# A change to a kernel

A Trainium2 kernel in raw Bass. Each change is traced through the code before it is run; then its result is given, and at the end why.

## The inputs

The reference program's inputs, by name, type and shape:

~~~text
x: float32 [64, 64, 16, 16]
L0_conv_gamma1: float32 [64]
L0_conv_beta1: float32 [64]
L0_conv_w1: float32 [64, 64, 3, 3]
L0_conv_gamma2: float32 [64]
L0_conv_beta2: float32 [64]
L0_conv_w2: float32 [64, 64, 3, 3]
L0_conv_pat: int32 [3, 3]
L0_ffn_router_w: float32 [8, 64]
L0_ffn_w1: float32 [8, 682, 64]
L0_ffn_w2: float32 [8, 64, 682]
L0_ffn_w3: float32 [8, 682, 64]
~~~

## The kernel

This version passes the check below. Parts that the changes do not touch are left out, as marked.

~~~python
from contextlib import ExitStack
import concourse.bass as bass
from concourse import mybir
ALU = mybir.AluOpType
ACT = mybir.ActivationFunctionType
AX = mybir.AxisListType
F32 = mybir.dt.float32
F32R = mybir.dt.float32r
BF16 = mybir.dt.bfloat16
I32 = mybir.dt.int32
ROUND = 1.5 * 2.0 ** 23
LEVELS = 15.0
NOT_CHOSEN = -1e30
def conv_moe_kernel(nc, x, gamma1, beta1, w1, gamma2, beta2, w2, pat, router_w, ew1, ew2, ew3, out):
    N, C, H, W = x.shape
    E, HID, _ = ew1.shape
    HW = H * W
    HALF = N // 2
    S = 512
    IMG = S // HW
    NS = HALF * HW // S
    G = S // 128
    GH = 2 * G
    NP = NS // 2
    GP = 2 * GH
    TOK = N * HW
    TAPS = 9
    ROW = C + 2
    T = 512
    TH = T // 2
    REG = TOK + T
# ... lines 32 to 47 stand in the diff
    xv = x.rearrange("(h p i) c a b -> h p c i (a b)", h=2, i=2 * IMG)
    outv = out.rearrange("(h p i) c a b -> h p c i (a b)", h=2, i=2 * IMG)
    xs = nc.dram_tensor("expert_rows", [E * REG + TH, ROW], F32).ap()
    yout = nc.dram_tensor("result_rows", [2 * TOK, C], F32).ap()
    wsc = nc.dram_tensor("expert_w13", [E * 128, WST], F32).ap()
    w2sc = nc.dram_tensor("expert_w2", [E * 128, KT * C], F32).ap()
    with ExitStack() as ctx:
        def sb(name, shape, dt=F32):
            return ctx.enter_context(nc.sbuf_tensor(name, shape, dt))
        def sem(name):
            return ctx.enter_context(nc.semaphore(name))
        bank = [ctx.enter_context(nc.psum_tensor(f"bank{i}", [128, 512], F32)) for i in range(8)]
        ident = sb("ident", [128, 128])
        same_half = sb("same_half", [128, 128])
        pair = sb("pair", [128, 128])
        half_col = sb("half_col", [128, 2])
        fold = sb("fold", [128, C])
        before = sb("before", [128, 128], BF16)
        ident_bf = sb("ident_bf", [128, 128], BF16)
        ones_bf = sb("ones_bf", [128, 128], BF16)
        centre = sb("centre_half", [128, 128])
        first_pref = sb("first_pref", [128, GP, E])
# ... lines 70 to 76 stand in the diff
        xb = sb("x_all", [128, NS * S])
        yb = sb("y_and_rows", [128, NS * GH * ROW])
        rows_all = yb[:, :].rearrange("p (s g r) -> p s g r", s=NS, g=GH)
        cb = sb("conv1_all", [128, NS * S])
# ... lines 81 to 97 left out
        sq = sb("squares", [128, 2, S])
# ... lines 99 to 114 left out
        mm = sb("route_pref", [128, GP])
# ... lines 116 to 118 left out
        base = sb("base", [128, E])
# ... lines 120 to 123 left out
        tm = sb("tile_map_work", [128, 8, LV, E])
        run = sb("tile_map_sums", [128, 2, 2 * LV * E])
        th = sb("half_map_work", [128, 6, E])
        tcol = sb("tile_map_col", [128, 5])
# ... lines 128 to 143 stand in the diff
            n = 1
            for d in shape:
                n *= d
            v = cb[:, free[0]:free[0] + n]
            free[0] += n
            assert free[0] <= NS * S
            if len(shape) == 1:
                return v
            names = "abc"[:len(shape)]
# ... lines 153 to 167 stand in the diff
        gb_in = sem("gamma_beta_in")
        const_p = sem("const_pool")
# ... lines 170 to 179 left out
        y_rdy = sem("y_ready")
        x_res = sem("x_plus_y_done")
# ... lines 182 to 195 left out
        aff_rdy = sem("affine_ready")
# ... lines 197 to 216 left out
        w_in = sem("w13_in")
        w2_in = sem("w2_in")
        wt_ps = sem("w_turned")
        wt_sb = sem("w_stacked")
        w_out = sem("w_out")
        ex_rdy = sem("exp_ready")
        ex_go = sem("exp_go")
        dummy_out = sem("dummy_out")
# ... lines 225 to 231 stand in the diff
        split_rdy = sem("split_ready")
        xt_rdy = sem("xT_ready")
        xt_sb = sem("xT_copied")
        h1_rdy = sem("h1_ready")
        h3_rdy = sem("h3_ready")
        silu_rdy = sem("silu_ready")
        mul_rdy = sem("hidden_ready")
        w2_rdy = sem("w2_done")
        y_sb = sem("y_copied")
        ro_rdy = sem("rows_out_ready")
        yr_sb = sem("y_rows_ready")
        y_out = [sem(f"y_scatter{v}") for v in range(4)]
# ... lines 244 to 252 left out
        def wait_apart(eng, sem_, value):
            eng.wait_ge(sem_, value)
            eng.sem_inc(passed, 1)
        def stripe(t, s):
            return t[:, bass.ds(s * S, S)]
# ... lines 258 to 278 left out
        def tiles(eng, tile):
            for v in range(4):
                tile(v, v, (0, 0, 0), first=v == 0)
            with eng.Fori(1, NF // 4 - 1) as four:
                for v in range(4):
                    tile(4 * four + v, v, (0, 0, 0))
            tile(NF - 4, 0, (0, 0, 0))
            tile(NF - 3, 1, (0, 0, 0))
            tile(NF - 2, 2, (0, 0, 1))
            tile(NF - 1, 3, (0, 1, 1))
            with eng.Fori(NF // 4, NT // 4 - 1) as four:
                for v in range(4):
                    tile(4 * four + v, v, (1, 1, 1))
            tile(NT - 4, 0, (1, 1, 1))
            tile(NT - 3, 1, (1, 1, 1))
            tile(NT - 2, 2, (1, 1, 1), last=2)
# ... lines 295 to 302 stand in the diff
        wmt_ps, wma_ps = bank[5][0:2, 0:C], bank[5][0:C, C:C + 2]
        sqs = [sq[:, :, :], cb[:, 0:2 * S].rearrange("p (u n) -> p u n", u=2)]
        rT_ps, lg_ps, pos_ps = bank[2:4], bank[4][:, 0:GP * E], bank[5][:, 0:(GP + 1) * E]
        fin_ps = [bank[0:2], bank[2:4]]
# ... lines 307 to 311 left out
        def _(sp):
            for p in range(NP):
                if p >= 2:
                    sp.wait_ge(x_in[p % 2], 32 * (p // 2))
# ... lines 316 to 318 left out
                if p == 1:
                    for k, w in enumerate((w1, w2)):
                        sp.dma_start(wc[:, k, :], w.rearrange("o i a b -> o (i a b)")).then_inc(small_in, 16)
                    sp.dma_start(pati[:], pat.rearrange("a b -> (a b)").partition_broadcast(C)).then_inc(small_in, 16)
                    sp.dma_start(rw[:], router_w).then_inc(small_in, 16)
# ... lines 324 to 327 left out
            sp.wait_ge(const_v, 1)
            sp.dma_start(xs[DUMMY:DUMMY + TH, :].rearrange("(p g) c -> p g c", g=2),
                         pad_rows[:]).then_inc(dummy_out, 16)
            def weights_in(e):
                for k, w in enumerate((ew1, ew3)):
                    we = w.rearrange("e h c -> e (h c)")
# ... lines 334 to 347 stand in the diff
            with sp.Fori(0, E - 1) as e:
                sp.wait_ge(wt_ps, 3 * e + 2)
                weights_in(e + 1)
                sp.wait_ge(wt_sb, 3 * e + 3)
                weights2_in(e + 1)
                weights_out(e)
            sp.wait_ge(wt_sb, 3 * E)
# ... lines 355 to 361 stand in the diff
            def load_rows(j, u, two=0):
                sp.wait_ge(split_rdy, j + 1)
                n = T >> two
                for i in range(1 + two):
                    at = tmap[0:1, two, bass.ds(2 * j - 2 * NF + i if two else j, 1)]
                    src = sp.value_load(at, min_val=0, max_val=DUMMY if two else DUMMY - T)
                    sp.dma_start(xrow[u][:, 2 * i:2 * i + n // 128, :],
                                 xs[bass.ds(src, n), :].rearrange("(p g) c -> p g c", g=n // 128)
                                 ).then_inc(xr_in[i][u], 16)
            def load_weights(j, u, two=0, first=False):
                for i in range(1 + two):
                    at = tmap[0:1, 2 + two, bass.ds(2 * j - 2 * NF + i if two else j, 1)]
                    exp = sp.value_load(at, min_val=0, max_val=(E - 1) * 128)
# ... lines 375 to 408 stand in the diff
                for k in range(2):
                    sp.dma_start(yk[k][p].rearrange("q (i n) -> q i n", i=2),
                                 yout[p * 4 * S + k * TOK:(p + 1) * 4 * S + k * TOK, :]
                                 .rearrange("(i q g) c -> q i (g c)", i=2, g=GH)).then_inc(yk_in[p], 16)
            for p in range(NP):
                sp.wait_ge(o_rdy, 2 * p + 6)
# ... lines 415 to 417 left out
            sp.wait_ge(o_out, 32 * NP)
        @block.gpsimd
        def _(pool):
# ... lines 421 to 425 left out
            made(nc.gpsimd.affine_select(out=ident[:], in_=ident[:], compare_op=ALU.not_equal, fill=1.0,
                                         base=0, pattern=[[-1, 128]], channel_multiplier=1))
            made(nc.gpsimd.tensor_copy(ident_bf[:], ident[:]))
            made(nc.gpsimd.memset(before[:], 1.0))
            made(nc.gpsimd.affine_select(out=before[:], in_=before[:], compare_op=ALU.is_gt, fill=0.0,
                                         base=0, pattern=[[1, 128]], channel_multiplier=-1))
            iota = lambda t, pattern, base, cm: made(nc.gpsimd.iota(t, pattern=pattern, base=base,
                   channel_multiplier=cm, allow_small_or_imprecise_dtypes=True))
            iota(first_pref[:], [[0, GP], [-1, E]], E, 0)
# ... lines 435 to 441 stand in the diff
            for t in (chosen, rwt, wblk, *qpad):
                ins = nc.gpsimd.memset(t[:], 0.0)
# ... lines 444 to 456 stand in the diff
                if i % (2 * GH) == 0:
# ... lines 458 to 460 left out
                nc.gpsimd.indirect_dma_start(
                    xs, bass.IndirectOffsetOnAxis(ap=slot_all[:, s, k * GH + g:k * GH + g + 1], axis=0),
# ... lines 463 to 494 stand in the diff
                y = yk[1][p].rearrange("p (g c) -> p g c", g=GP)
                nc.gpsimd.tensor_tensor(y, y, gate_of(1, p), ALU.mult).then_inc(g2_rdy, 1)
        @block.scalar
        def _(act):
            act.sem_inc(c1_rdy, 2)
            act.sem_inc(x1_kept, 2)
            act.sem_inc(y_sb, 1)
            act.wait_ge(small_in, 16 * NSMALL)
            nc.scalar.activation(wc[:], wc[:], ACT.Tanh).then_inc(th_rdy, 1)
            def square(p):
                v = p % 2
                for u in range(2):
# ... lines 507 to 511 left out
                    nc.scalar.activation(stripe(yb, s), cen_ps[v][u][:], ACT.Copy).then_inc(y_cen, 1)
# ... lines 513 to 536 left out
            def blocks(k):
# ... lines 538 to 540 left out
                nc.scalar.activation(wblk[64:128, k, :, 64:128], turned[64:128], ACT.Copy).then_inc(wb_rdy, 1)
# ... lines 542 to 552 left out
            def affine(l, s, u):
                act.wait_ge(qp_rdy, s + l * NS + 1)
                nc.scalar.activation(qt[u][:], stripe(cb if l else yb, s), ACT.Relu,
                                     bias=aff[:, l, 1:2], scale=aff[:, l, 0:1]).then_inc(q_rdy, 1)
            def keep_conv1(s, u):
                act.wait_ge(cv_rdy, s + 3)
                nc.scalar.activation(stripe(cb, s), conv_ps[u][:], ACT.Copy).then_inc(c1_rdy, 1)
            act.wait_ge(bva_rdy, 1)
            nc.scalar.activation(bt[:, 0, 1:2], bt[:, 0, 0:1], ACT.Sqrt).then_inc(bsd_rdy, 1)
            act.wait_ge(aff_rdy, 1)
# ... lines 563 to 565 left out
            act.wait_ge(aff_rdy, 2)
            def squares(p):
                for u in range(2):
                    s = 2 * p + u
                    act.wait_ge(x1_rdy, s + 3)
                    nc.scalar.activation(stripe(xb, s), x1[u][:], ACT.Copy).then_inc(x1_kept, 1)
                for u in range(2):
                    act.wait_ge(rT_rdy, 2 * p + u + 1)
                    nc.scalar.activation(sq[:, u, :], rT_ps[u][:], ACT.Square).then_inc(rs_rdy, 1)
            def route(p, first=False, last=0):
                act.wait_ge(rsd_rdy, 2 * p + 1)
                nc.scalar.activation(st[:, 1, :], st[:, 0, :], ACT.Sqrt).then_inc(rsd_rdy, 1)
                if not last:
# ... lines 579 to 595 stand in the diff
                nc.scalar.activation(w2s[0:HR, HT, :], w_bank(2)[0:HR, HT * C:KT * C],
                                     ACT.Copy).then_inc(wt_sb, 1)
                if last != 1:
# ... lines 599 to 604 left out
            nc.scalar.activation(lg[:], lg[:], ACT.Exp).then_inc(ex_rdy, 1)
            nc.scalar.activation(top2[:], top2[:], ACT.Exp).then_inc(ex_rdy, 1)
            nc.scalar.activation(silu_first[:], half_col[:, 0:1], ACT.Silu)
            def silu(j, k):
                act.wait_ge(h1_rdy, KT * j + k + 1)
                if k < HT:
                    nc.scalar.activation(sbuf[k % 3][:], h1_ps[k % 3][:], ACT.Silu).then_inc(silu_rdy, 1)
                else:
                    nc.scalar.activation(sbuf[k % 3][0:HR, 0:TH], h1_ps[k % 3][0:HR, 0:TH], ACT.Silu)
                    act.wait_ge(h3_rdy, KT * j + k + 1)
                    nc.scalar.activation(sbuf[k % 3][0:HR, TH:T], h3_ps[k % 3][0:HR, TH:T],
# ... lines 616 to 626 stand in the diff
                    copy_y(j - 1, 1 - u)
                for k in range(KT):
                    silu(j, k)
                if last != 1:
                    copy_xT(j + 1, 1 - u)
# ... lines 632 to 643 left out
        def _(dve):
            class Chain:
                base = 0
                def begin(self, n=0, per=0):
                    self.at, self.k, self.per = n, 0, per
                    return self
                def __call__(self, ins, *between):
# ... lines 651 to 654 left out
                    dve.wait_ge(self.sem, self.base + self.at * self.per + self.k)
                def end(self):
# ... lines 657 to 666 left out
            dve.sem_inc(mul_rdy, 3)
# ... lines 668 to 689 left out
            V.tensor_reduce(wmax[:], wc[:], AX.X, ALU.max, apply_absolute_value=True).then_inc(wm_rdy, 1)
# ... lines 691 to 696 left out
            V.tensor_copy(wmax_spread[:], wmax_row[:].broadcast_to([2, C])).then_inc(wmr_rdy, 1)
# ... lines 698 to 709 left out
            def spread(p):
# ... lines 711 to 714 left out
                V.tensor_copy(wide[:], st[:, 2, :].unsqueeze(2).broadcast_to([128, GP, C])).then_inc(rstd_rdy, 1)
                c.end()
            def norm(p, u):
# ... lines 718 to 720 left out
                V.tensor_tensor(stripe(yb, s), stripe(yb, s), bc_ps[u][:], ALU.mult).then_inc(y_rdy, 1)
            def stats0(p):
                for u in range(2):
                    s = 2 * p + u
                    dve.wait_ge(y_rdy, s + 2)
                    V.bn_stats(bn[:, 0, s, :], stripe(yb, s)).then_inc(st_rdy, 1)
# ... lines 727 to 740 left out
            dve.wait_ge(st_rdy, NS)
# ... lines 742 to 745 left out
            V.tensor_copy(rwt[64:128, E:2 * E], bank[7][64:128, 0:E]).then_inc(rwt_rdy, 1)
            def batch_norm(l, of):
# ... lines 748 to 767 left out
                V.scalar_tensor_tensor(aff[:, l, 1:2], gb[:, 2 * l + 1:2 * l + 2], LEVELS, t[:, 3:4],
                                       ALU.mult, ALU.subtract).then_inc(aff_rdy, 1)
            q_chain = chain("vector_quant")
            def quant_round(l, s, u):
                dve.wait_ge(q_rdy, s + l * NS + 1)
                V.tensor_scalar(qt[u][:], qt[u][:], LEVELS, ROUND, ALU.min, ALU.add).then_inc(q_chain.sem, 1)
            def quant_pad(l, s, u):
                dve.wait_ge(q_chain.sem, s + l * NS + 1)
                dve.wait_ge(cv_rdy, s + l * NS + 1)
# ... lines 777 to 790 left out
            pipelined(dve, lambda s, u: quantise(0, s, u),
                      lambda s, u: None if isinstance(s, int) and s == 0 else stats1(s - 1, 1 - u), NS)
            stats1(NS - 1, 1)
            batch_norm(1, 1.0 / (LEVELS * LEVELS))
            r_chain = chain("vector_route")
# ... lines 796 to 802 stand in the diff
                                       ALU.mult, ALU.add).then_inc(x1_rdy, 1)
            def of_pair(t, p):
                v = t[:, bass.ds(2 * p, 2)]
# ... lines 806 to 864 left out
            V.memset(mm[:], 0.0).then_inc(ex_go, 1)
# ... lines 866 to 875 stand in the diff
            one(V.tensor_copy(begin[:, 1:LV, :], cum[:, 0:LV - 1, :]))
            one(V.tensor_tensor(tiles_of, cum, begin, ALU.subtract))
            Z = LV * E
# ... lines 879 to 903 left out
            V.tensor_copy(twide[:, 0, :], tcol[:, 2:3].broadcast_to([128, 128])).then_inc(map_rdy, 1)
            dve.wait_ge(mapT_rdy, 1)
            V.tensor_scalar(expert_of[:, 0, :], bank[5][:, 128:256], -1.0, float(E), ALU.mult, ALU.add)
            V.tensor_copy(tmap[:, 0, :], bank[5][0:1, 0:128])
            V.tensor_scalar(tmap[:, 2, :], bank[5][0:1, 128:256], 128.0, None, ALU.mult).then_inc(tmap_rdy, 1)
            rest, first, nh, ah, inh, less = (th[:, k] for k in range(6))
            one(V.tensor_scalar(first, tmp[:, LV - 1, :], float(NF), 0.0, ALU.add, ALU.max))
            one(V.tensor_tensor(first, first, tiles_of[:, LV - 1, :], ALU.min))
            one(V.scalar_tensor_tensor(first, first, float(T), begin[:, LV - 1, :], ALU.mult, ALU.add))
            one(V.tensor_tensor(rest, cnt[:, LV - 1, :], first, ALU.subtract))
            one(V.tensor_scalar(nh, rest, TH / 2 - 0.5, 1.0 / TH, ALU.add, ALU.mult))
            one(V.tensor_scalar(nh, nh, ROUND, -ROUND, ALU.add, ALU.add))
            less_before(less, nh)
            place(ah, inh, less, nh, first, TH, region[:, 0, :], expert_no[:, 0, :], 1)
            one(V.tensor_scalar(tcol[:, 4:5], tcol[:, 4:5], -float(DUMMY), float(DUMMY), ALU.mult, ALU.add))
            V.tensor_tensor(tcol[:, 1:2], tcol[:, 1:2], tcol[:, 4:5], ALU.add)
            V.tensor_copy(twide[:, 1, :], tcol[:, 3:4].broadcast_to([128, 128])).then_inc(map_rdy, 1)
# ... lines 921 to 923 left out
            V.tensor_scalar(tmap[:, 3, :], bank[5][0:1, 384:512], 128.0, None, ALU.mult).then_inc(tmap_rdy, 1)
            d_chain = chain("vector_split")
            def split(j, u, two=0):
                c = d_chain.begin(j, 1)
                dve.wait_ge(xr_in[0][u], (j - u) * 8 + 16)
                if two:
# ... lines 930 to 936 stand in the diff
                    ins = V.tensor_scalar(second[u][:, n * i:n * i + n], xrow[u][:, n * i:n * i + n, C + 1],
                                          expert_of[:, two, at], float(TOK), ALU.not_equal, ALU.mult)
# ... lines 939 to 945 stand in the diff
                dve.wait_ge(silu_rdy, n + 1)
                dve.wait_ge(h3_rdy, n + 1)
                dve.wait_ge(w2_rdy, KT // 2 * j + k // 2)
                if k < HT:
                    V.tensor_tensor(hbuf[k], sbuf[k % 3], h3_ps[k % 3][:], ALU.mult).then_inc(mul_rdy, 1)
                else:
                    V.tensor_tensor(hbuf[k][0:HR, 0:TH], sbuf[k % 3][0:HR, 0:TH],
# ... lines 953 to 977 stand in the diff
            one(V.reciprocal(g0, gsum[:]))
# ... lines 979 to 984 left out
            def add(p):
                for u in range(2):
                    s = 2 * p + u
                    dve.wait_ge(fin_rdy, s + 9)
                    V.tensor_tensor(stripe(xb, s), stripe(xb, s), fin_ps[p % 2][u][:], ALU.add).then_inc(o_rdy, 1)
# ... lines 990 to 997 left out
        def _(pe):
            mm = nc.tensor.matmul
# ... lines 1000 to 1006 left out
            def centred(p):
                for u in range(2):
# ... lines 1009 to 1012 left out
                    mm(cen_ps[p % 2][u][:], centre[:], stripe(xb, s), start=True, stop=True).then_inc(cen_rdy, 1)
# ... lines 1014 to 1020 left out
            def spread(p):
                pe.wait_ge(rstd_rdy, p + 1)
                for u in range(2):
                    if p >= 1:
                        pe.wait_ge(y_rdy, 2 * p + u)
# ... lines 1026 to 1033 left out
            mm(wmt_ps, wmax[:], ident[0:C, 0:C], start=True, stop=True).then_inc(wmt_rdy, 1)
            var(0)
            pe.wait_ge(wmr_rdy, 1)
            mm(wma_ps, wmax_spread[:], ident[0:2, 0:2], start=True, stop=True).then_inc(wma_rdy, 1)
# ... lines 1038 to 1053 left out
            nc.tensor.transpose(bank[7][:, 0:E], rwc[:].rearrange("e d c -> e (d c)"), ident[0:E, 0:E]).then_inc(rT2, 1)
            def pair_up(l):
                pe.wait_ge(agg_rdy, l + 1)
                mm(bank[6][:, 0:2], pair[:], mv2[:, l, :], start=True, stop=True).then_inc(pr_rdy, 1)
            def conv(l, s, u):
                pe.wait_ge(qp_rdy, s + l * NS + 3)
# ... lines 1060 to 1072 left out
            def turn_rows(p):
# ... lines 1074 to 1080 left out
                for u in range(2):
                    for g in range(G):
                        ins = mm(lg_ps[:, 16 * (G * u + g):16 * (G * u + g) + 16], x1[u][:, 128 * g:128 * g + 128],
                                 rwt[:], start=True, stop=True)
                ins.then_inc(lg_rdy, 1)
            def conv_pair(p):
# ... lines 1087 to 1093 stand in the diff
                    ins = nc.tensor.transpose(w_bank(t // 4)[:, 128 * (t % 4):128 * (t % 4) + 128], wr[:, t, :, :].rearrange("p k c -> p (k c)"), ident[:])
# ... lines 1095 to 1102 stand in the diff
                w2v = wr2[:, 0:HT * 128].rearrange("c (p t) -> c t p", t=HT)
                for t in range(HT):
                    nc.tensor.transpose(w_bank(2)[:, C * t:C * t + C], w2v[:, t, :], ident[0:C, 0:C])
                nc.tensor.transpose(w_bank(2)[0:HR, C * HT:C * KT], wr2[:, HT * 128:HID],
                                    ident[0:C, 0:C]).then_inc(wt_ps, 1)
# ... lines 1108 to 1124 left out
            for i in range(2):
                pe.wait_ge(map_rdy, i + 1)
# ... lines 1127 to 1139 stand in the diff
                if k == 0:
                    pe.wait_ge(wt_in[0][u], (j - u) * 16 + 32)
                    if two:
                        pe.wait_ge(wt_in[1][u], (j - NF - u) * 16 + 32)
                    pe.wait_ge(xt_sb, j + 1)
                pe.wait_ge(mul_rdy, n + 1)
# ... lines 1146 to 1180 stand in the diff
                u = v % 2
                for k in range(KT):
                    up(j, u, k, two[0])
# ... lines 1184 to 1195 stand in the diff
                for u in range(2):
                    for g in range(G):
                        ins = nc.tensor.transpose(fin_ps[p % 2][u][:, 128 * g:128 * g + 128],
                                                  yk[0][p][:, S * u + 128 * g:S * u + 128 * g + 128], ident[:])
# ... lines 1200 to 1202 left out
def kernel(**inputs):
# ... lines 1204 to 1209 left out
    for name in _INS:
        a = np.ascontiguousarray(inputs[name])
        arrays[f"in_{name}"] = a
        args.append(nc.dram_tensor(f"in_{name}", a.shape, mb.dt.from_np(a.dtype), kind="ExternalInput").ap())
    shape = inputs['x'].shape
    args.append(nc.dram_tensor("out_0", shape, mb.dt.from_np(np.dtype("float32")), kind="ExternalOutput").ap())
# ... lines 1216 to 1218 left out
~~~

## The check

Each version is built for the chip and then run in the instruction-level simulator with its race detector on. The run must end, and the outputs must be finite and agree with the reference within bounds. A version can fail by a data race, a semaphore race, a deadlock, NaN or inf, wrong values, a read of memory that it has not written, or a refusal by the build. The simulator fills memory that was never written with NaN and refuses most reads of bytes that still belong to an earlier tile. The race detector takes semaphore waits and drains, with what follows from them, as order. Queue order serves between TensorE's matmuls and transposes, except in the row-tile case below; on another engine it does not order a compute instruction's write after an earlier compute instruction's read, whatever the distance. It also counts as data races, when nothing orders them, two engines on one PSUM bank and 32-partition quadrant, reads included; two matmuls from different row tiles of one tiling mode into one bank and quadrant; and two Pool instructions in which different Q7 cores both read or both write the same 16 partitions, the cores being counted from each operand's start partition. A wait on an engine's compute instruction covers its earlier compute instructions. Most reads of SBUF or PSUM bytes last written under another tensor's name are refused, padding included.

## Change 1, to the kernel above

~~~diff
--- before.py
+++ after.py
@@ -32,16 +32,16 @@
     DUMMY = E * REG
     SNAPS = tuple(range(4, NS + 1))
     FULL = [(2 * TOK * n // NS - E * (T - 1)) // T // 4 * 4 for n in SNAPS]
-    ROWS_AHEAD, ROWS_PER_TILE = 100, 3.2
+    ROWS_AHEAD, ROWS_PER_TILE = 110, 4.0
+    RING = 12
     NF = FULL[-1]
     NH = ((2 * TOK - NF * T) // TH + E - 1 + 1) // 2 * 2
     NT = NF + NH // 2
-    NPAD = E * (TH // 128)
     HT = HID // 128
     HR = HID - HT * 128
     KT = HT + 1
-    WST = KT * 128
     TAIL = HT * 128
+    WST = 2 * TAIL + 128
     TAIL3 = 64
     LV = len(SNAPS)
     assert NS == 16 and C == 64 and E == 8 and KT == 6 and HR <= 64 and NT % 4 == 0
@@ -70,7 +70,6 @@
         expert_no = sb("expert_no", [128, LV, E])
         region = sb("region", [128, LV, E])
         tile_no = sb("tile_no", [128, 1])
-        pad_off = sb("pad_off", [128, TH // 128, E])
         token0 = sb("token0", [128, GP])
         pad_rows = sb("pad_rows", [128, 2, ROW])
         silu_first = sb("silu_first", [128, 1])
@@ -128,16 +127,14 @@
         twide = sb("tile_map_wide", [128, 2, 128])
         expert_of = sb("tile_expert", [128, 2, 128])
         tmap = sb("tile_map", [1, 4, 128], I32)
-        padf = sb("pad_slot_f", [128, TH // 128, E])
-        padi = sb("pad_slot", [128, TH // 128, E], I32)
+        ends = sb("region_ends", [1, E], I32)
         wr = sb("w13_rows", [128, HT, 2, C])
-        wt = sb("w13_tail", [HR, 3, C])
+        wt = sb("w13_tail", [HR, 2, C])
         wr2 = sb("w2_rows", [C, HID])
-        wstk = sb("w13_stacked", [128, WST])
+        wstk = sb("w13_stacked", [128, TAIL + 128])
         w2s = sb("w2_stacked", [128, KT, C])
-        wbuf = [[sb(f"w13_{u}", [128, WST])[:, :] for u in range(2)]]
+        wbuf = [sb(f"w13_{u}", [128, WST]) for u in range(2)]
         w2buf = [[sb(f"w2_{u}", [128, KT, C])[:, :, :] for u in range(2)]]
-        wbuf.append([sb("w13_second", [128, WST])[:, :], wstk[:, :]])
         w2buf.append([yb[:, u * KT * C:(u + 1) * KT * C].rearrange("p (k c) -> p k c", k=KT) for u in range(2)])
         free = [0]
         def carve(*shape):
@@ -153,15 +150,14 @@
             return v.rearrange(f"p ({' '.join(names)}) -> p {' '.join(names)}",
                                **{names[i]: shape[i] for i in range(1, len(shape))})
         xrow = [carve(4, ROW) for u in range(2)]
-        hl = [carve(4, 2, C) for u in range(2)]
+        xpair = [carve(2, 2, C) for u in range(2)]
         sbuf = [carve(T) for u in range(3)]
         hbuf = [carve(T) for k in range(HT)] + [wide[:].rearrange("p g c -> p (g c)")[:, 0:T]]
         second = [carve(4) for u in range(2)]
-        ysb = [carve(T) for u in range(2)]
-        yrow = [carve(4, C) for v in range(4)]
+        ysb = [sb(f"y_turned{u}", [128, TH]) for u in range(2)]
+        yrow = [carve(4, C) for r in range(RING - 1)] + [sq[:, 0, 0:4 * C].rearrange("p (g c) -> p g c", g=4)]
         dest_all = sb("dest_all", [128, NT, 4], I32)
-        destc = [sb(f"dest_now{v}", [128, 4], I32) for v in range(4)]
-        xT = [sb(f"xT_{u}", [128, T]) for u in range(2)]
+        xT = [sb(f"xT_{u}", [128, TH]) for u in range(2)]
         yk = [[t[:, p * GP * C:(p + 1) * GP * C] for p in range(NP)] for t in (yb, cb)]
         x_in = [sem(f"x_in{u}") for u in range(2)]
         small_in = sem("small_in")
@@ -225,7 +221,7 @@
         map_rdy = sem("map_cols_ready")
         mapT_rdy = sem("map_turned")
         tmap_rdy = sem("tile_map_ready")
-        padi_rdy = sem("pad_slots_ready")
+        ends_rdy = sem("region_ends_ready")
         pad_out = sem("pad_out")
         xr_in = [[sem(f"{n}_rows_in{u}") for u in range(2)] for n in ("tile", "second")]
         wt_in = [[sem(f"{n}_w_in{u}") for u in range(2)] for n in ("tile", "second")]
@@ -295,8 +291,8 @@
             tile(NT - 1, 3, (1, 1, 1), last=1)
         conv_ps = [bank[0], bank[1]]
         w_bf = [bank[6 + k][:, 128:512].bitcast(BF16)[:, 0:TAPS * C] for k in range(2)]
-        h1_ps, h3_ps, y_ps = bank[0:3], bank[3:6], bank[6]
-        turn_ps = bank[7]
+        h1_ps, h3_ps = bank[0:3], bank[3:6]
+        y_ps, out_ps, turn_ps = bank[6][:, 0:TH], bank[6][:, TH:T], bank[7][:, 0:TH]
         def w_bank(b):
             return bank[6 + b % 2]
         cen_ps, bc_ps, var_ps = [bank[0:2], bank[2:4]], bank[4:6], bank[6:8]
@@ -334,14 +330,17 @@
                     sp.dma_start(wr[:, :, k, :],
                                  we[bass.ds(e, 1), 0:HT * 128 * C].rearrange("a (p t c) -> (a p) t c", p=128, t=HT)
                                  ).then_inc(w_in, 16)
-                    for i in ((0, 2), (1,))[k]:
-                        sp.dma_start(wt[:, i, :],
-                                     we[bass.ds(e, 1), HT * 128 * C:HID * C].rearrange("a (p n) -> (a p) n", p=HR)
-                                     ).then_inc(w_in, 16)
+                    sp.dma_start(wt[:, k, :],
+                                 we[bass.ds(e, 1), HT * 128 * C:HID * C].rearrange("a (p n) -> (a p) n", p=HR)
+                                 ).then_inc(w_in, 16)
             def weights2_in(e):
                 sp.dma_start(wr2[:], ew2[bass.ds(e, 1), :, :].rearrange("a c h -> (a c) h")).then_inc(w2_in, 16)
             def weights_out(e):
-                sp.dma_start(wsc[bass.ds(e * 128, 128), :], wstk[:]).then_inc(w_out, 16)
+                for h in range(2):
+                    to = wsc[bass.ds(e * 128 + C * h, C), :]
+                    sp.dma_start(to[:, 0:TAIL], wstk[0:C, 0:TAIL]).then_inc(w_out, 16)
+                    sp.dma_start(to[:, TAIL:2 * TAIL], wstk[C:2 * C, 0:TAIL]).then_inc(w_out, 16)
+                    sp.dma_start(to[:, 2 * TAIL:WST], wstk[0:C, TAIL:TAIL + 128]).then_inc(w_out, 16)
                 sp.dma_start(w2sc[bass.ds(e * 128, 128), :], w2s[:].rearrange("p k c -> p (k c)")).then_inc(w_out, 16)
             weights_in(0)
             weights2_in(0)
@@ -355,7 +354,7 @@
             weights_out(E - 1)
             sp.wait_ge(dummy_out, 16)
             sp.wait_ge(tmap_rdy, 1)
-            sp.wait_ge(w_out, 32 * E)
+            sp.wait_ge(w_out, 112 * E)
             def scattered(stripes):
                 for u in range(2):
                     sp.wait_ge(scat[u], 16 * 2 * GH * ((stripes + 1 - u) // 2))
@@ -375,34 +374,37 @@
                     if not first and i == 0:
                         sp.wait_ge(h1_rdy, KT * j - KT)
                         sp.wait_ge(h3_rdy, KT * j - KT)
-                    sp.dma_start(wbuf[i][u], wsc[bass.ds(exp, 128), :]).then_inc(wt_in[i][u], 16)
+                    if two:
+                        sp.dma_start(wbuf[u][C * i:C * i + C, :], wsc[bass.ds(exp + C * i, C), :]).then_inc(wt_in[i][u], 16)
+                    else:
+                        sp.dma_start(wbuf[u][:], wsc[bass.ds(exp, 128), :]).then_inc(wt_in[0][u], 16)
                     if not first and i == 0:
                         sp.wait_ge(w2_rdy, KT // 2 * j - KT // 2 + 2)
                     sp.dma_start(w2buf[i][u].rearrange("p k c -> p (k c)"), w2sc[bass.ds(exp, 128), :]
                                  ).then_inc(wt_in[i][u], 16)
+            def pad(e):
+                end = sp.value_load(ends[0:1, e:e + 1], min_val=0, max_val=DUMMY - TH)
+                sp.dma_start(xs[bass.ds(end, TH), :].rearrange("(p g) c -> p g c", g=2), pad_rows[:]).then_inc(pad_out, 16)
             scattered(SNAPS[0])
             for u in range(2):
                 load_rows(u, u)
                 load_weights(u, u, first=True)
-            for u in range(2):
-                load_rows(2 + u, u)
-            for j in range(2, NF - 2):
+            for j in range(2, NF):
+                if j in FULL:
+                    scattered(SNAPS[FULL.index(j) + 1])
+                load_rows(j, j % 2)
                 load_weights(j, j % 2)
-                if j + 2 in FULL:
-                    scattered(SNAPS[FULL.index(j + 2) + 1])
-                load_rows(j + 2, j % 2)
+                if j == 2:
+                    sp.wait_ge(ends_rdy, 1)
+                if j - 2 < E:
+                    pad(j - 2)
             sp.wait_ge(tmap_rdy, 2)
-            sp.wait_ge(pad_out, 16 * NPAD)
-            for u in range(2):
-                load_weights(NF - 2 + u, u)
-                load_rows(NF + u, u, two=1)
-            with sp.Fori(NF // 2, NT // 2 - 1) as pair_:
+            sp.wait_ge(pad_out, 16 * E)
+            with sp.Fori(NF // 2, NT // 2) as pair_:
                 j = 2 * pair_
                 for u in range(2):
+                    load_rows(j + u, u, two=1)
                     load_weights(j + u, u, two=1)
-                    load_rows(j + u + 2, u, two=1)
-            for u in range(2):
-                load_weights(NT - 2 + u, u, two=1)
             for v in range(4):
                 sp.wait_ge(y_out[v], 64 * (NT // 4))
             for p in range(NP):
@@ -435,7 +437,6 @@
             iota(expert_no[:], [[0, LV], [1, E]], 0, 0)
             iota(region[:], [[0, LV], [1, E]], 0, 0)
             iota(tile_no[:], [[0, 1]], 0, 1)
-            iota(pad_off[:], [[128, TH // 128], [0, E]], 0, 1)
             iota(token0[:], [[2 * S, 2], [1, GH]], 0, GH)
             made(nc.gpsimd.memset(ones_bf[:], 1.0))
             pool.sem_inc(const_p, 1)
@@ -444,13 +445,17 @@
             ins.then_inc(zero_p, 1)
             pool.wait_ge(small_in, 16 * NSMALL)
             made(nc.gpsimd.tensor_copy(patf[:], pati[:]))
+            def residual(s):
+                pool.wait_ge(y_rdy, s + 2)
+                nc.gpsimd.dma_start(stripe(xb, s), stripe(yb, s), accum_op=ALU.add).then_inc(x_res, 16)
+            for s in range(4):
+                residual(s)
             pool.wait_ge(wq_rdy, 4)
             wv = wc[:].rearrange("o k (i t) -> o (k i) t", t=TAPS)
             nc.gpsimd.tensor_tensor(wv, wv, patf[:].unsqueeze(1).broadcast_to([C, 2 * C, TAPS]),
                                     ALU.mult).then_inc(wmask_rdy, 1)
-            pool.wait_ge(aff_rdy, 1)
-            with pool.Fori(0, NS) as s:
-                nc.gpsimd.tensor_tensor(stripe(xb, s), stripe(xb, s), stripe(yb, s), ALU.add).then_inc(x_res, 1)
+            for s in range(4, NS):
+                residual(s)
             def scatter_row(i):
                 s, k, g = i // (2 * GH), i % (2 * GH) // GH, i % GH
                 u = s % 2
@@ -463,32 +468,21 @@
                     rows_all[:, s, g, :], None).then_inc(scat[u], 16)
             def scatter_y(j, v):
                 wait_apart(pool, yr_sb, j + 3)
+                if j >= 4:
+                    wait_apart(pool, y_out[v], 64 * (j // 4))
                 for g in range(4):
                     nc.gpsimd.indirect_dma_start(
-                        yout, bass.IndirectOffsetOnAxis(ap=destc[v][:, g:g + 1], axis=0),
-                        yrow[v][:, g, :], None, bounds_check=2 * TOK - 1, oob_is_err=False
+                        yout, bass.IndirectOffsetOnAxis(ap=dest_all[:, j, g:g + 1], axis=0),
+                        yrow[j % RING][:, g, :], None, bounds_check=2 * TOK - 1, oob_is_err=False
                     ).then_inc(y_out[v], 16)
-            def scatter_pad(i):
-                if i == 0:
-                    wait_apart(pool, padi_rdy, 1)
-                nc.gpsimd.indirect_dma_start(
-                    xs, bass.IndirectOffsetOnAxis(ap=padi_flat[:, i:i + 1], axis=0),
-                    pad_rows[:, 0, :], None).then_inc(pad_out, 16)
-            padi_flat = padi[:].rearrange("p i e -> p (i e)")
-            done, padded = 0, 0
-            for j in range(NF - 2):
+            done = 0
+            for j in range(NT):
                 upto = min(int(ROWS_AHEAD + ROWS_PER_TILE * j), 2 * GH * NS)
                 while done < upto:
                     scatter_row(done)
                     done += 1
-                for _ in range(4 if done == 2 * GH * NS else 0):
-                    if padded < NPAD:
-                        scatter_pad(padded)
-                        padded += 1
                 scatter_y(j, j % 4)
-            assert done == 2 * GH * NS and padded == NPAD
-            for j in range(NF - 2, NT):
-                scatter_y(j, j % 4)
+            assert done == 2 * GH * NS
             pool.wait_ge(gate_rdy, 1)
             for p in range(NP):
                 pool.wait_ge(yk_in[p], 32)
@@ -579,17 +573,14 @@
                     for u in range(2):
                         affine(1, 2 * p + 4 + u, u)
                 if not first:
-                    wait_apart(act, w_out, 32 * p)
+                    wait_apart(act, w_out, 112 * p)
                 act.wait_ge(wt_ps, 3 * p + 1)
                 nc.scalar.activation(wstk[:, 0:512], w_bank(0)[:], ACT.Copy).then_inc(wt_sb, 1)
                 act.wait_ge(wt_ps, 3 * p + 2)
                 nc.scalar.activation(wstk[:, 512:TAIL], w_bank(1)[:, 0:128], ACT.Copy)
-                for r, i in ((slice(0, C), 0), (slice(C, 2 * C), 1)):
-                    nc.scalar.activation(wstk[r, TAIL:TAIL + HR], w_bank(1)[r, 128 + 128 * i:128 + 128 * i + HR],
-                                         ACT.Copy)
-                    ins = nc.scalar.activation(wstk[r, TAIL + TAIL3:TAIL + TAIL3 + HR],
-                                               w_bank(1)[r, 256 - 128 * i:256 - 128 * i + HR], ACT.Copy)
-                ins.then_inc(wt_sb, 1)
+                nc.scalar.activation(wstk[0:C, TAIL:TAIL + 128].rearrange("p (k n) -> p k n", k=2)[:, :, 0:HR],
+                                     w_bank(1)[0:C, 128:128 + 2 * TAIL3].rearrange("p (k n) -> p k n", k=2)[:, :, 0:HR],
+                                     ACT.Copy).then_inc(wt_sb, 1)
                 act.wait_ge(wt_ps, 3 * p + 3)
                 nc.scalar.activation(w2s[:, 0:HT, :].rearrange("p k c -> p (k c)"), w_bank(2)[:, 0:HT * C],
                                      ACT.Copy)
@@ -616,11 +607,11 @@
                                          ACT.Silu).then_inc(silu_rdy, 1)
             def copy_xT(j, u):
                 act.wait_ge(xt_rdy, j + 1)
-                nc.scalar.activation(xT[u][:], turn_ps[:], ACT.Copy).then_inc(xt_sb, 1)
+                nc.scalar.activation(xT[u][:], turn_ps, ACT.Copy).then_inc(xt_sb, 1)
             def copy_y(j, u):
                 act.wait_ge(w2_rdy, KT // 2 * j + KT // 2 + 2)
                 act.wait_ge(ro_rdy, j + 1)
-                nc.scalar.activation(ysb[u], y_ps[:], ACT.Copy).then_inc(y_sb, 1)
+                nc.scalar.activation(ysb[u][:], y_ps, ACT.Copy).then_inc(y_sb, 1)
             def tile(j, v, two, first=False, last=0):
                 u = v % 2
                 if not first:
@@ -796,7 +787,7 @@
             def add_conv(p, u):
                 s = 2 * p + u
                 dve.wait_ge(cv_rdy, s + NS + 3)
-                dve.wait_ge(x_res, NS)
+                dve.wait_ge(x_res, 16 * NS)
                 dve.wait_ge(x1_kept, s + 1)
                 dve.wait_ge(lg_rdy, p + 1)
                 V.scalar_tensor_tensor(x1[u][:], conv_ps[u][:], 1.0 / (LEVELS * LEVELS), stripe(xb, s),
@@ -866,10 +857,8 @@
             tiles_of, begin, cnt, a, in_, tmp = (tm[:, k] for k in range(6))
             flat = lambda v: v.rearrange("p l e -> p (l e)")
             cum = tm[:, 6]
-            for n in range(TH // 128):
-                V.tensor_tensor(padf[:, n, :], pad_off[:, n, :], base[:], ALU.add)
             one(V.tensor_tensor(cnt, counts, region[:], ALU.subtract))
-            V.tensor_copy(padi[:], padf[:]).then_inc(padi_rdy, 1)
+            V.tensor_copy(ends[:], base[0:1, :]).then_inc(ends_rdy, 1)
             one(V.tensor_scalar(tmp, cnt, -(T / 2 - 0.5), 1.0 / T, ALU.add, ALU.mult))
             one(V.tensor_scalar(cum, tmp, ROUND, -ROUND, ALU.add, ALU.add))
             V.memset(begin[:, 0, :], 0.0)
@@ -930,7 +919,6 @@
                     dve.wait_ge(xr_in[1][u], (j - NF - u) * 8 + 16)
                 if not isinstance(j, int) or j >= 2:
                     dve.wait_ge(xt_rdy, j - 1)
-                xr = xrow[u][:, :, 0:C]
                 n = 4 >> two
                 for i in range(1 + two):
                     at = bass.ds(2 * j - 2 * NF + i if two else j, 1)
@@ -939,7 +927,7 @@
                 c(ins)
                 V.tensor_tensor(dest_all[:, bass.ds(j, 1), :].rearrange("p a g -> p (a g)"), second[u][:],
                                 xrow[u][:, :, C], ALU.add)
-                V.tensor_copy(hl[u], xr.unsqueeze(2).broadcast_to([128, 4, 2, C])).then_inc(split_rdy, 1)
+                V.tensor_copy(xpair[u], xrow[u][:, :, 0:C].rearrange("p (h q) c -> p q h c", h=2)).then_inc(split_rdy, 1)
                 c.end()
             def hidden(j, u, k):
                 n = KT * j + k
@@ -953,25 +941,31 @@
                                     h1_ps[k % 3][TAIL3:TAIL3 + HR, 0:TH], ALU.mult)
                     V.tensor_tensor(hbuf[k][0:HR, TH:T], sbuf[k % 3][0:HR, TH:T],
                                     h3_ps[k % 3][TAIL3:TAIL3 + HR, TH:T], ALU.mult).then_inc(mul_rdy, 1)
-            def rows_out(j, v):
+            def rows_out(j, v, r):
                 dve.wait_ge(ro_rdy, j + 3)
-                if not isinstance(j, int) or j >= 4:
-                    dve.wait_ge(y_out[v], (j - v) * 16)
-                V.tensor_reduce(yrow[v], turn_ps[:].rearrange("p (g h c) -> p g c h", g=4, h=2), AX.X, ALU.add)
-                V.tensor_copy(destc[v][:], dest_all[:, bass.ds(j, 1), :].rearrange("p a g -> p (a g)")
-                              ).then_inc(yr_sb, 1)
-            def tile(j, v, two, first=False, last=0):
-                u = v % 2
+                if not isinstance(j, int) or j >= RING:
+                    dve.wait_ge(y_out[v], 16 * (j - v - RING + 4))
+                V.tensor_copy(yrow[r].rearrange("p (h q) c -> p q h c", h=2),
+                              out_ps.rearrange("p (q h c) -> p q h c", q=2, h=2)).then_inc(yr_sb, 1)
+            def tile(j, r, prev=True):
+                u = r % 2
                 for k in range(KT):
                     hidden(j, u, k)
-                    if k == 1 and not first:
-                        rows_out(j - 1, (v - 1) % 4)
-                if not last:
-                    split(j + 2, u, two[2])
+                    if k == 1 and prev:
+                        rows_out(j - 1, (r - 1) % 4, (r - 1) % RING)
+                if not isinstance(j, int) or j + 2 < NT:
+                    split(j + 2, u, 1 if isinstance(j, int) and j + 2 >= NF else 0)
             split(0, 0)
             split(1, 1)
-            tiles(dve, tile)
-            rows_out(NT - 1, 3)
+            for j in range(RING + 1):
+                tile(j, j % RING, prev=j > 0)
+            turns = (NF - 2 - RING - 1) // RING
+            with dve.Fori(1, turns + 1) as turn:
+                for r in range(RING):
+                    tile(RING * turn + r + 1, (r + 1) % RING)
+            for j in range(RING * (turns + 1) + 1, NT):
+                tile(j, j % RING)
+            rows_out(NT - 1, 3, (NT - 1) % RING)
             g0, g1 = gate[:, 0], gate[:, 1]
             dve.wait_ge(ex_rdy, 2)
             one(V.tensor_reduce(gsum[:], lg[:], AX.X, ALU.add))
@@ -1087,7 +1081,7 @@
                 for u in range(2):
                     conv(1, 2 * p + u, u)
             def stack_weights(p):
-                pe.wait_ge(w_in, 80 * p + 80)
+                pe.wait_ge(w_in, 64 * p + 64)
                 if not isinstance(p, int) or p >= 1:
                     pe.wait_ge(wt_sb, 3 * p)
                 for t in range(HT):
@@ -1095,8 +1089,8 @@
                     if t == 3:
                         ins.then_inc(wt_ps, 1)
                 for i in range(2):
-                    ins = nc.tensor.transpose(w_bank(1)[:, 128 + 128 * i:128 + 128 * i + HR],
-                                              wt[:, i:i + 2, :].rearrange("p k c -> p (k c)"), ident[0:HR, 0:HR])
+                    ins = nc.tensor.transpose(w_bank(1)[0:C, 128 + TAIL3 * i:128 + TAIL3 * i + HR], wt[:, i, :],
+                                              ident[0:HR, 0:HR])
                 ins.then_inc(wt_ps, 1)
                 pe.wait_ge(w2_in, 16 * p + 16)
                 wait_apart(pe, wt_sb, 3 * p + 1)
@@ -1127,13 +1121,12 @@
                 mm(bank[5][0:1, 256 * i:256 * i + 128], tcol[:, i:i + 1], ident[:], start=True, stop=True)
                 mm(bank[5][:, 256 * i + 128:256 * i + 256], twide[:, i, :], ident[:], start=True, stop=True
                    ).then_inc(mapT_rdy, 1)
-            def turn(j, u, first=False):
+            def turn(j, u):
                 pe.wait_ge(split_rdy, j + 3)
-                if not first:
-                    pe.wait_ge(yr_sb, j + 1)
-                for g in range(4):
-                    ins = nc.tensor.transpose(turn_ps[:, 128 * g:128 * g + 128],
-                                              hl[u][:, g, :, :].rearrange("p d c -> p (d c)"), ident[:])
+                if not isinstance(j, int) or j >= 1:
+                    pe.wait_ge(xt_sb, j)
+                for q in range(2):
+                    ins = nc.tensor.transpose(turn_ps[:, 128 * q:128 * q + 128], xpair[u][:, q, :, :].rearrange("p h c -> p (h c)"), ident[:])
                 ins.then_inc(xt_rdy, 1)
             def up(j, u, k, two=0):
                 n = KT * j + k
@@ -1146,35 +1139,30 @@
                 if k == HT:
                     for i, (ps, rdy) in enumerate(((h1_ps, h1_rdy), (h3_ps, h3_rdy))):
                         rows_, r = slice(TH * i, TH * i + TH), slice(C * i, C * i + C)
-                        mm(ps[k % 3][:, rows_], wbuf[i * two][u][r, TAIL:TAIL + 128], xT[u][r, rows_],
+                        mm(ps[k % 3][:, rows_], wbuf[u][r, 2 * TAIL:WST], xT[u][r, :],
                            start=True, stop=True).then_inc(rdy, 1)
                     return
-                for i in range(1 + two):
-                    rows_ = slice(TH * i, TH * i + (T >> two))
-                    for ps, h, rdy in ((h1_ps, 0, h1_rdy), (h3_ps, C, h3_rdy)):
-                        ins = mm(ps[k % 3][:, rows_], wbuf[i][u][h:h + C, 128 * k:128 * k + 128], xT[u][h:h + C, rows_],
-                                 start=True, stop=True)
-                        if i == two:
-                            ins.then_inc(rdy, 1)
+                w, xa, xb_ = wbuf[u], xT[u][0:C, :], xT[u][C:2 * C, :]
+                b1, b3 = slice(128 * k, 128 * k + 128), slice(TAIL + 128 * k, TAIL + 128 * k + 128)
+                mm(h1_ps[k % 3][:, 0:TH], w[0:C, b1], xa, start=True, stop=True)
+                mm(h3_ps[k % 3][:, TH:T], w[C:2 * C, b3], xb_, start=True, stop=True)
+                mm(h3_ps[k % 3][:, 0:TH], w[0:C, b3], xa, start=True, stop=True).then_inc(h3_rdy, 1)
+                mm(h1_ps[k % 3][:, TH:T], w[C:2 * C, b1], xb_, start=True, stop=True).then_inc(h1_rdy, 1)
             def down(j, u, k, two=0):
                 if k == 0:
                     pe.wait_ge(y_sb, j + 1)
+                    pe.wait_ge(yr_sb, j + 2)
                 wait_apart(pe, mul_rdy, KT * j + k + 5)
-                for e in range(1 + two):
-                    rows_ = slice(TH * e, TH * e + (T >> two))
-                    for i in range(k, k + 2):
-                        h = 64 * (i % 2)
-                        ins = mm(y_ps[h:h + 64, rows_], w2buf[e][u][:, i, :], hbuf[i][:, rows_],
-                                 start=i < 2 and e == 0, stop=i >= KT - 2 and e == two)
+                for i in range(k, k + 2):
+                    for h in range(2):
+                        ins = mm(y_ps[C * h:C * h + C, :], w2buf[h * two][u][:, i, :], hbuf[i][:, TH * h:TH * h + TH],
+                                 start=i == 0, stop=i == KT - 1)
                 ins.then_inc(w2_rdy, 1)
-            def rows_out(j, u, last=False):
+            def rows_out(j, u):
                 pe.wait_ge(y_sb, j + 2)
-                if not last:
-                    pe.wait_ge(xt_sb, j + 2)
-                else:
-                    pe.wait_ge(yr_sb, j + 2)
-                for g in range(4):
-                    ins = nc.tensor.transpose(turn_ps[:, 128 * g:128 * g + 128], ysb[u][:, 128 * g:128 * g + 128],
+                pe.wait_ge(yr_sb, j + 2)
+                for q in range(2):
+                    ins = nc.tensor.transpose(out_ps[:, 128 * q:128 * q + 128], ysb[u][:, 128 * q:128 * q + 128],
                                               ident[:])
                 ins.then_inc(ro_rdy, 1)
             def tile(j, v, two, first=False, last=0):
@@ -1184,12 +1172,12 @@
                     if k == 2 and not first:
                         rows_out(j - 1, 1 - u)
                 if last != 1:
-                    turn(j + 1, 1 - u, first)
+                    turn(j + 1, 1 - u)
                 for k in range(0, KT, 2):
                     down(j, u, k, two[0])
-            turn(0, 0, True)
+            turn(0, 0)
             tiles(pe, tile)
-            rows_out(NT - 1, 1, True)
+            rows_out(NT - 1, 1)
             for p in range(NP):
                 pe.wait_ge(g1_rdy, p + 1)
                 pe.wait_ge(o_rdy, 2 * p + 2)
~~~

### Trace

1. Hunks, in order.
 - Constants: WST becomes 2·640+128 = 1408. RING = 12, and the row scatters run ahead by 110 + 4j.
 - Allocations: `ends` replaces `padf`/`padi`. `wt` has two planes, `wstk` is [128,768], and `wbuf` is two [128,1408] tensors. `xpair` replaces `hl`, `xT` and `ysb` have 256 columns, and `yrow` has 12 slots (the last in `sq`).
 - PSUM: `y_ps` and `out_ps` share bank 6; `turn_ps` is half of bank 7.
 - SP: six `wsc` stores per expert, new load order, `pad(e)` by direct DMA.
 - Pool: residual by accumulating DMA; `scatter_y` reads `dest_all`.
 - ACT: one tail copy, `w_out` at 112p.
 - DVE: `x_res` at 16·NS, `ends`, `xpair`, `rows_out`, a 12-tile loop.
 - PE: `w_in` at 64, tail transposes, `turn`, `up`, `down`, `rows_out`.

2. Constants. With NS = 16 and S = 512, HALF·HW = 8192, TOK = 16384 and T = 512. `FULL` runs 8, 12, …, 56, so NF = 56, NH = 24, NT = 68. KT = 6, HT = 5, G = 4, GH = 8.

3. Does the carve still fit `cb`? xrow takes 528, xpair 512, sbuf 1536, five hbuf 2560, second 8, and eleven yrow 2816. That is 7960 columns of 8192, so the assertion holds. SBUF growth is a few KiB against removed tensors; the whole total cannot be formed from printed lines.

4. Residual DMA. `residual(s)` waits `y_rdy >= s + 2`, the value `stats0` uses for stripe s. `stripe(xb, s)` was read by the `centred` matmul, which precedes that norm by its semaphores. `add_conv` waits `x_res >= 16 * NS`, the full total, so partial completions of sixteen DMAs cannot meet it. Pool now needs four norms before `wmask_rdy`. Whether an earlier norm depends on the mask lies in lines left out (513-536, 698-709).

5. Weight staging. `weights_in` issues four DMAs, 64 per expert, and PE waits `64 * p + 64`. Each `weights_out` issues 3·2+1 = 7 DMAs, 112, matching `112 * p` and `112 * E`. ACT increments `wt_sb` three times per expert, as before. Tail transposes write `w_bank(1)[0:C, 128+64i : +HR]`, and one copy moves both into `wstk[0:C, 640:768]`. The pad columns beyond HR are still read by the store; their writer is among lines left out, and the earlier store read them too.

6. Weight loads. For a full tile, one DMA fills 128 rows. For a double tile, rows 64i..64i+63 come from `exp + C*i`, and each half holds w1, w3 and the tail. `wt_in` rises 32 per tile per lane, matching `(j-u)*16+32`. Reuse of `wbuf[u]` waits `KT*j - KT` on both `h1_rdy` and `h3_rdy`, which is all of tile j−2.

7. SP progress. `load_rows(j)` now follows `load_weights(j-1)`, which needs tile j−3 finished. Tile j−3's last foreign need is `turn(j-2)` after split j−2, whose rows were loaded two turns back, so no cycle forms. At j = 8 SP needs 80 scattered rows; Pool issues 110 before `scatter_y(0)`. At j = 8+4m it needs 80+16m, while Pool behind tile j−3 has issued 130+16m. All 256 rows are out by j = 37, so the assertion holds.

8. Pads. `ends` is written before `ends_rdy`, and SP waits for it at j = 2. End is at most (E−1)·REG + TOK = DUMMY − 512, inside the stated `max_val`. The 256 rows lie above the final count, so scatters and full-tile loads do not touch them. Half tiles wait `pad_out >= 16 * E`.

9. The ring. DVE `Fori(1, 4)` covers tiles 13..48, then Python covers 49..67. `rows_out(12)` waits `y_out[0] >= 16*(12-0-8)` = 64, which is tile 0's four scatters. `scatter_y(j)` waits `64 * (j // 4)` on its lane first, so a later tile's increments cannot stand in. For tile 23, slot 11, lane 3: 16·(23−3−8) = 192, exactly tiles 3, 7 and 11. The ring closes.

10. Can two engines meet in bank 6? `rows_out(j-1)` on PE waits `y_sb >= j+1` (copy_y(j−1) done) and `yr_sb >= j+1` (DVE done with tile j−2). `down(j)` waits `yr_sb >= j+2`, DVE's read of tile j−1. `copy_y(j)` follows `down(j)`, and DVE's read of tile j follows PE's `rows_out(j)`. Every pair is ordered. The accumulations at h = 0 and 1 sit in different quadrants, all with 128-row operands, so neither `start` clears the other's bits.

11. Layouts. `xpair[p,q,h,c]` takes row group 2h+q, its transpose puts h·64+c on partitions, and `yrow` inverts that order. The token halves agree with `up` and `down`.

12. What do the four new matmuls in `up` do to the array and banks? First trip, j = 0, k = 0, banks 0 and 3:
 - `mm(h1_ps[k % 3][:, 0:TH], w[0:C, b1], xa…)`: operand rows 0..63, bank 0.
 - `mm(h3_ps[k % 3][:, TH:T], w[C:2 * C, b3], xb_…)`: operand rows 64..127, bank 3, columns 256..511.
 - `mm(h3_ps[k % 3][:, 0:TH], w[0:C, b3], xa…)`: rows 0..63, bank 3, columns 0..255.
 - `mm(h1_ps[k % 3][:, TH:T], w[C:2 * C, b1], xb_…)`: rows 64..127, bank 0.

 All have 64 contraction rows and 128 output partitions: one tiling mode, row tiles 0 and 64. The second and third write all four quadrants of bank 3 from different row tiles; the first and fourth do so in bank 0.

13. Does anything order them? No wait or drain stands between the four lines; `.then_inc` on the third and fourth signals other engines only. The Trainium skill's PSUM page says different row tiles may not access one bank at the same time, that software must keep them apart, and that such writes raise a collision. Disjoint columns do not help, because the unit is bank and quadrant. Queue order is no cover across row tiles.

14. Did the removed code have this? It sent `h = 0` only to h1 banks and `h = C` only to h3 banks, so each bank saw one row tile. The retained tail branch still does: i = 0 to h1, i = 1 to h3. The conflict is therefore new, and it arises for k = 0..4 in every tile.

15. Weighing. Semaphore counts, the ring, bank 6 and staging close on the printed lines; the mask dependence in step 4 and the pad columns in step 5 rest on unseen lines. The row-tile conflict is in straight-line code with no intervening wait, met at the first expert tile on any schedule. The forecast is that the race detector reports two PE writes to one PSUM bank from different row tiles.

Verdict before the run: it fails with a data race (chance of passing: 5 in 100).

### Result

The version failed with a data race.

~~~text
PsumBankConflict: PSUM bank conflict (core 0): PE WRITE(bank3) and the earlier PE WRITE(bank3) both use PSUM bank 3, partitions 0-31, and nothing orders them: the earlier instruction is PE instruction #831 and engine PE is only synchronized with PE instructions through #829. PSUM collision: two Tensor Engine matmuls from different row tiles (stationary operands at SBUF partitions 64 and 0, tiling mode 64x128) write the same PSUM bank quadrant (partitions 0-127 and 0-127) without ordering. The PE array runs different row tiles of one tiling mode concurrently; on trn2 this is NRT error 1004 (PSUM_COLLISION) at 4 or more fp32 columns per matmul and silently wrong sums at 1-2 columns.
Prior Instruction I-9309 :  PE Matmult out=[dt.float32@bank3_set+256:[[512, 128], [1, 256]]] in=[dt.float32@xT_0_set+16384:[[256, 64], [1, 256]], dt.float32@w13_0_set+90752:[[1408, 64], [1, 128]]] start_tensor_calc=True stop_tensor_calc=True tile_size=(64, 128) tile_position=(64, 0) 
Current Instruction I-9310 :  PE Matmult out=[dt.float32@bank3_set:[[512, 128], [1, 256]]] in=[dt.float32@xT_0_set:[[256, 64], [1, 256]], dt.float32@w13_0_set+640:[[1408, 64], [1, 128]]] start_tensor_calc=True stop_tensor_calc=True tile_size=(64, 128) tile_position=(0, 0)  update:S[h3_ready]++1
~~~

## Trying a fix

Steps 12 and 13 found it: at j = 0, k = 0, bank3 takes #831, I-9309, from row tile 64 and then I-9310 from row tile 0. The fourth matmul meets the first likewise. A PE wait on the second matmul's completion orders both pairs.

~~~diff
--- before.py
+++ after.py
@@ -229,4 +229,5 @@
         xt_rdy = sem("xT_ready")
         xt_sb = sem("xT_copied")
+        up_half = sem("up_first_half")
         h1_rdy = sem("h1_ready")
         h3_rdy = sem("h3_ready")
@@ -1146,5 +1147,6 @@
                 b1, b3 = slice(128 * k, 128 * k + 128), slice(TAIL + 128 * k, TAIL + 128 * k + 128)
                 mm(h1_ps[k % 3][:, 0:TH], w[0:C, b1], xa, start=True, stop=True)
-                mm(h3_ps[k % 3][:, TH:T], w[C:2 * C, b3], xb_, start=True, stop=True)
+                mm(h3_ps[k % 3][:, TH:T], w[C:2 * C, b3], xb_, start=True, stop=True).then_inc(up_half, 1)
+                pe.wait_ge(up_half, HT * j + k + 1)
                 mm(h3_ps[k % 3][:, 0:TH], w[0:C, b3], xa, start=True, stop=True).then_inc(h3_rdy, 1)
                 mm(h1_ps[k % 3][:, TH:T], w[C:2 * C, b1], xb_, start=True, stop=True).then_inc(h1_rdy, 1)
~~~

The wait covers the first two matmuls before either bank changes row tile; bank reuse at k + 3 follows mul_rdy, and the tail keeps one row tile per bank. The count is HT * j + k + 1, since the tail returns without an increment. Each pair keeps its two row tiles. Risks are one more semaphore and a fault hidden behind this stop, in bank 6, the ring, half tiles or final totals, none of which the failed run exercised fully. Chance of passing: 74 in 100.

The patched version passed the check.

The pass bears out the cause: with the wait on `up_half` between the pairs, no conflict is reported, in the tail either. The patch cures the fault: the second pair now starts after the first has completed, and the two matmuls of each pair, which write different banks, stay unordered. Another place to mend is the split of banks: keep each token half in its own bank, as the tail does, and let the `silu` and `hidden` reads follow.

## Why change 1 failed

Queue order does not serve between different row tiles of one tiling mode that write one bank and quadrant. The rule is in the check and in the Trainium skill's PSUM page, which leaves the ordering to software. Before change 1 the `h` loop sent row tile 0 only to h1 banks and row tile 64 only to h3 banks. The fault is real on a chip: these matmuls write 256 columns, far above the four from which error 1004 is given.

The trace in hindsight. The forecast was right, and steps 12 and 13 decided it. Steps 4 and 5 rested on left-out lines, for the mask dependence and the pad columns, and step 10 takes the starting value of `yr_sb` from unseen lines. The failed run reached the expert matmuls, so the mask dependence did not deadlock it. The patched version leaves the staging, ring and bank 6 code as it was and passes, so the simulator accepts those; a chip run is not shown.

To carry over. When matmuls whose stationary operands have fewer than 128 rows are redistributed over PSUM, list for each bank and quadrant the start partition of the stationary operand of every matmul that writes it: two different row tiles of one tiling mode there need an order beyond queue order, by a wait or a drain or what follows from one, whatever columns they use.
